# A change to a kernel

A Trainium2 kernel in raw Bass. Each change is traced through the code before it is run; then its result is given, and at the end why.

## The inputs

From the reference program:

~~~python
kernel_name = 'mk_xattn_ffn_d4_seqx_r8_f9d2dc'
~~~

The reference program's inputs, by name, type and shape:

~~~text
x: float32 [16, 128, 256]
ctx_2048: float32 [16, 128, 256]
fside_S2_0: float32 [128]
mask_SxS2_bc0: bool [128, 128]
mask_BxS2_bk0: bool [16, 128]
L0_xattn_Wq: float32 [256, 256]
L0_xattn_bq: float32 [256]
L0_xattn_Wk: float32 [64, 256]
L0_xattn_bk: float32 [64]
L0_xattn_Wv: float32 [64, 256]
L0_xattn_bv: float32 [64]
L0_xattn_Wo: float32 [256, 256]
L0_xattn_bo: float32 [256]
L0_ffn_w_gate: float32 [1024, 256]
L0_ffn_w_up: float32 [1024, 256]
L0_ffn_w_down: float32 [256, 1024]
L1_xattn_k: float32 [16, 256]
L1_ffn_w_norm: float32 [256]
L1_ffn_w_router: float32 [256, 32]
L1_ffn_w_gate: float32 [32, 256, 176]
L1_ffn_w_up: float32 [32, 256, 176]
L1_ffn_w_down: float32 [32, 176, 256]
L1_ffn_sw_gate: float32 [256, 704]
L1_ffn_sw_up: float32 [256, 704]
L1_ffn_sw_down: float32 [704, 256]
L1_ffn_w_shared_gate: float32 [256, 1]
L2_xattn_Wq: float32 [256, 256]
L2_xattn_Wk: float32 [64, 256]
L2_xattn_Wv: float32 [64, 256]
L2_xattn_Wfc: float32 [256, 256]
L2_xattn_bfc: float32 [256]
L2_ffn_Wr: float32 [16, 256]
L2_ffn_bias: float32 [16]
L2_ffn_Wg: float32 [16, 256, 128]
L2_ffn_Wu: float32 [16, 256, 128]
L2_ffn_Wd: float32 [16, 128, 256]
L2_ffn_sWg: float32 [256, 128]
L2_ffn_sWu: float32 [256, 128]
L2_ffn_sWd: float32 [128, 256]
L3_ffn_gate_kernel: float32 [256, 8]
L3_ffn_wi_0: float32 [8, 256, 256]
L3_ffn_wi_1: float32 [8, 256, 256]
L3_ffn_wo: float32 [8, 256, 256]
~~~

## The kernel

This version passes the check below. Parts that the changes do not touch are left out, as marked.

~~~python
import itertools
from contextlib import ExitStack, contextmanager
import numpy as np
import concourse.bass as bass
from concourse import mybir
P = 128
B = 16
T = B * P
D = 256
KC = D // P
H, HD = 32, 8
G = 8
R = H // G
W4 = 4 * P
LN_EPS = 1e-5
NEG = -1e30
F32 = mybir.dt.float32
BF16 = mybir.dt.bfloat16
U8 = mybir.dt.uint8
# ... lines 20 to 68 left out
class Core:
    def __init__(self, nc, ctx, dram):
        self.nc, self.ctx, self.dram = nc, ctx, dram
# ... lines 72 to 77 left out
        self.rows = nc.dram_tensor("expert_rows", (T, D), F32, kind="Internal").ap()
        self.results = nc.dram_tensor("expert_results", (MAX_SLOTS, D), F32, kind="Internal").ap()
        self.ffn_in = [ctx.enter_context(nc.semaphore(f"ffn_in{n}")) for n in range(3)]
        self.had_in = ctx.enter_context(nc.semaphore("had_in"))
        self.k_rows = nc.dram_tensor("k_rows", (B, G * HD, P), F32, kind="Internal").ap()
        self.xin_in = [ctx.enter_context(nc.semaphore(f"xin_in{r}")) for r in range(2 * RING)]
        self.gathered = [ctx.enter_context(nc.semaphore(f"gathered{r}")) for r in range(RING)]
        self.result_out = [ctx.enter_context(nc.semaphore(f"result_out{r}")) for r in range(RING)]
        self.n_xin_in, self.n_gathered = [0] * 2 * RING, [0] * RING
        self.n_result_out = 0
        self.cleared = ctx.enter_context(nc.semaphore("results_cleared"))
        self.conv_in = ctx.enter_context(nc.semaphore("conv_in"))
        self.x_out = ctx.enter_context(nc.semaphore("x_out"))
        self.experts_in = {n: ctx.enter_context(nc.semaphore(f"{n}_experts_in")) for n in ("l2f", "l3f")}
# ... lines 92 to 94 left out
        self.head_of_row = self.sb("head_of_row", [P, R])
        self.odd_head_of_row = self.sb("odd_head_of_row", [P, 2])
        self.early = ctx.enter_context(ExitStack())
# ... lines 98 to 102 left out
        self.w_all = self.sb("w_all", [P, P, 6], F32, self.early)
        self.w_mean, self.w_scale = (self.sb(n, [P, 3], F32, self.early) for n in ("w_mean", "w_scale"))
        self.w_sums = nc.dram_tensor("weight_sums", (P, 6), F32, kind="Internal").ap()
        self.sums_out, self.sums_in = (ctx.enter_context(nc.semaphore(n)) for n in ("sums_out", "sums_in"))
        self.ctxT = self.sb("ctxT_all", [P, KC, B, P], F32, self.early)
# ... lines 108 to 113 stand in the diff
        return (ctx or self.ctx).enter_context(self.nc.psum_tensor(name, shape, dt))
    def sem(self, name, ctx):
        s = ctx.enter_context(self.nc.semaphore(name))
        self.stage_sems.append(s.num)
        return s
    @contextmanager
    def stage(self):
        self.stage_sems = []
        with ExitStack() as st:
            yield st
        nums = sorted(self.stage_sems)
        first = nums[0]
        for n, following in zip(nums, nums[1:] + [-1]):
            if following != n + 1:
                self.nc.gpsimd.sem_clear(range(first, n + 1))
                first = following
    def xt(self, b):
        return self.x[:, bass.ds(b * D, D)]
def keep_busy(pe, core, out, n):
    for _ in range(n):
        pe.matmul(out[:, 0:W4].rearrange("p (r k) -> p r k", r=4), core.identb[:, :],
                  core.identb[:, :].unsqueeze(1).broadcast_to([P, 4, P]), start=True, stop=True)
# ... lines 136 to 145 left out
def normalise(dve, core, out, b):
    return dve.tensor_scalar(out, core.xt(b), core.stats[:, bass.ds(b, 1), 0], core.rstd[:, bass.ds(b, 1)],
                             ALU.subtract, ALU.mult)
def load_inputs(core):
    nc, dram = core.nc, core.dram
# ... lines 151 to 164 stand in the diff
            pool.memset(core.ident[:, :], 0.0).then_inc(const, 1)
            pool.memset(core.identb[:, :], 0.0).then_inc(const, 1)
            pool.wait_ge(const, 3)
            for m in (core.ident, core.identb):
                pool.affine_select(out=m[:, :], in_=m[:, :], compare_op=ALU.not_equal, fill=1.0, base=0,
                                   pattern=[[-1, P]], channel_multiplier=1).then_inc(const, 1)
            pool.memset(band[:, :, :], 1.0).then_inc(const, 1)
            pool.wait_ge(const, 6)
            pool.affine_select(out=band[:, :, :].rearrange("p g r -> p (g r)"), in_=band[:, :, :].rearrange("p g r -> p (g r)"), compare_op=ALU.is_ge, fill=0.0, base=0,
                               pattern=[[-HD, P // HD]], channel_multiplier=1).then_inc(const, 1)
# ... lines 175 to 180 stand in the diff
            dve.tensor_reduce(core.head_of_row[:, :], core.ident[:, :].rearrange("p (n r) -> p r n", r=R), AX.X, ALU.add)
            dve.tensor_reduce(core.odd_head_of_row[:, :], band[:, :, :].rearrange("p g (odd two) -> p odd g two", two=2),
                              AX.XY, ALU.add)
            dve.tensor_copy(core.same_block[:, :].rearrange("p (h i) -> p h i", i=HD),
# ... lines 185 to 191 stand in the diff
                row_stats(dve, core, b)
            finish_stats(dve, core)
def load_ahead(core, sp, b):
    if b < 3:
        for half in range(2):
            sp.dma_start(core.ffn_raw[b][:, half * FF:half * FF + FF],
                         core.dram[("l0f_wg", "l0f_wu", "l0f_wd")[b]][:, half * FF:half * FF + FF]).then_inc(core.ffn_in[b], 16)
    elif b == 3:
        sp.dma_start(core.had[:, :], core.dram["had"]).then_inc(core.had_in, 16)
        sp.dma_start(core.skip[:, :], core.dram["skip"].rearrange("(p a) -> p a", a=1)).then_inc(core.conv_in, 16)
    elif b < 4 + KC:
        sp.dma_start(core.ctxT[:, b - 4, :, :], core.dram["ctxT"][:, :, b - 4, :].rearrange("b p t -> p b t"))\
          .then_inc(core.conv_in, 16)
    elif b < 8:
        part = slice((b - 6) * 8, (b - 6) * 8 + 8)
        sp.dma_start(core.taps[:, part, :], core.dram["l1a_taps"][:, part, :]).then_inc(core.conv_in, 16)
def hold_experts(core, name, ctx):
    E, FE = EXPERTS[name]
    FCH = min(FE, P)
    core.experts[name] = (core.sb(f"{name}_w_gu_all", [P, E * KC * 2 * FE], F32, ctx),
                          core.sb(f"{name}_w_d_all", [FCH, E * (FE // FCH) * D], F32, ctx))
def load_experts(core, sp, name):
    w_gu_all, w_d_all = core.experts[name]
    E = EXPERTS[name][0]
    for buf, key in ((w_gu_all, "w_gu"), (w_d_all, "w_d")):
        sp.dma_start(buf[:, :].rearrange("p (e n) -> p e n", e=E), core.dram[f"{name}_{key}"]
                     .rearrange("e p c n -> p e (c n)")).then_inc(core.experts_in[name], 16)
V_STEP = P + 16
def gqa_attention(core, name, w, masked):
# ... lines 221 to 228 stand in the diff
        bias_o = sb("bias_o", [P, D])
        if masked:
            bias_q, bias_kv = sb("bias_q", [P, KC]), sb("bias_kv", [P, 1])
            pad_u8, pair_u8 = sb("pad_u8", [P, T], U8), sb("pair_u8", [P, P], U8)
            pad_neg, pair_neg = sb("pad_neg", [P, T], BF16), sb("pair_neg", [P, P], BF16)
            mask = [sb(f"mask{u}", [P, P], BF16) for u in range(2)]
        ctxT = [sb(f"ctxT{u}", [P, KC, P]) for u in range(2)]
# ... lines 236 to 239 left out
        k_head = [sb(f"k_head{u}", [P, KC, R, P]) for u in range(2)]
        v_aug = [sb(f"v_aug{u}", [P, KC * V_STEP]) for u in range(2)]
        neg_max = sb("neg_max", [P, 4, R])
        prob = [sb(f"prob{s}", [P, W4]) for s in range(8)]
        probT = [sb(f"probT{s}", [P, W4]) for s in range(8)]
        o_sb = sb("o_sb", [P, W4])
# ... lines 246 to 249 left out
        ps_s = [core.ps(f"{name}_ps_s{s}", [P, W4], F32, st) for s in range(4)]
        ps_t = [core.ps(f"{name}_ps_t{s}", [P, W4], F32, st) for s in range(2)]
        ps_o = core.ps(f"{name}_ps_o", [P, W4], F32, st)
        ps_io = core.ps(f"{name}_ps_io", [P, W4], F32, st)
        (w_in, const_done, mask_done, xn_done, xnT_put, xnT_done, q_put, q_done, kv_put, kv_done, k_out,
         k_spread, v_put, v_done, s_put, max_done, exp_done, t_put, t_done_v, t_done_a, pv_put, o_done, r_put, attn_done,
         a_put, a_done, y_put, y_read, rstd_done) = (sem(n) for n in (
             "w_in", "const_done", "mask_done", "xn_done", "xnT_put", "xnT_done", "q_put", "q_done",
             "kv_put", "kv_done", "k_out", "k_spread", "v_put", "v_done", "s_put", "max_done", "exp_done", "t_put",
# ... lines 259 to 265 stand in the diff
        by_act = () if masked else ((0, 3), (1, 1))
        def copies(b, c, j):
            to = [n for n in itertools.product(range(2), range(4)) if n <= (c, j)]
            on_act = sum(n in by_act for n in to)
            return b * (8 - len(by_act)) + len(to) - on_act, b * len(by_act) + on_act
# ... lines 271 to 279 left out
        def _(sp):
            def load_ctx(b, u):
                sp.dma_start(ctxT[u][:, :, :], dram["ctxT"][bass.ds(b, 1)].rearrange("a p c t -> p (a c) t"))\
                  .then_inc(ctx_in[u], 16)
            def keep_k(b, u):
                sp.wait_ge(kv_done, b + 1)
                sp.dma_start(core.k_rows[bass.ds(b, 1)].rearrange("a g t -> (a g) t"), kvT[u][G * HD:P, :])\
                  .then_inc(k_out, 16)
            def load_k(b, u):
                sp.wait_ge(k_out, b * 16 + 16)
                if after(b, 2):
                    sp.wait_ge(k_spread, b * 2 - 2)
                for c in range(KC):
                    rows = core.k_rows[bass.ds(b, 1), c * 32:c * 32 + 32, :].rearrange("a g t -> (a g) t")
                    sp.dma_start(kT[u][:, c, :], rows.unsqueeze(1).broadcast_to([32, R, P])).then_inc(k_in[u], 16)
            def turn(b, u):
                keep_k(b, u)
# ... lines 297 to 313 stand in the diff
            for b in range(B):
# ... lines 315 to 321 stand in the diff
                                 core.w_sums.rearrange("q n -> (q n)").partition_broadcast(P)).then_inc(core.sums_in, 16)
                load_ahead(core, sp, b)
        @block.gpsimd
        def _(pool):
            all_rstd(pool, core, rstd_done)
            for u in range(2):
                pool.memset(v_aug[u][:, :], 0.0).then_inc(const_done, 1)
# ... lines 329 to 339 stand in the diff
                if masked:
                    pool.tensor_tensor(mask[u][:, :], pair_neg[:, :], pad_neg[:, bass.ds(b * P, P)], ALU.add)\
                        .then_inc(mask_done, 1)
                pool.wait_ge(k_in[u], (b - u) * 16 + 32)
                for c in range(KC):
                    pool.tensor_tensor(k_head[u][:, c, :, :],
                                       kT[u][:, c:c + 1, :].broadcast_to([P, R, P]),
                                       core.head_of_row[:, :].unsqueeze(2).broadcast_to([P, R, P]), ALU.mult)\
                        .then_inc(k_spread, 1)
            def quantise(step):
# ... lines 350 to 353 left out
                pool.drain()
                if part == 0:
                    pool.tensor_scalar(raw, raw, core.w_scale[:, n:n + 1], MAGIC, ALU.mult, ALU.add)
                elif part == 1:
                    pool.tensor_scalar(raw, raw, MAGIC + 1.0, MAGIC - 1.0, ALU.min, ALU.max)
# ... lines 359 to 365 stand in the diff
                            quantise(step)
            else:
                over_tiles(pool, spread)
        @block.vector
        def _(dve):
# ... lines 371 to 386 left out
            def find_max(b, c, j):
                n = b * G + 4 * c + j
                dve.wait_ge(s_put, n + 1)
                dve.tensor_reduce(neg_max[:, j, :], ps_s[j][:, :].rearrange("p (r k) -> p r k", r=R),
                                  AX.X, ALU.max, negate=True).then_inc(max_done, 1)
            def copy_probT(b, c, j):
                if (c, j) in by_act:
                    return
                dve.wait_ge(t_put, b * G + 4 * c + j + 1)
# ... lines 396 to 398 left out
            def weigh(b, u):
# ... lines 400 to 403 left out
                dve.tensor_tensor(attn[u][:, :].rearrange("p (h d) -> p h d", h=H), o[:, :, 0:HD],
                                  recip[:, :].unsqueeze(2).broadcast_to([P, H, HD]), ALU.mult).then_inc(attn_done, 1)
# ... lines 406 to 410 left out
            def take_y(b):
                dve.wait_ge(y_put, b + 1)
                dve.tensor_tensor(y_sb[:, :], ps_io[:, D:2 * D], bias_o[:, :], ALU.add).then_inc(y_read, 1)
# ... lines 414 to 460 left out
            dve.wait_ge(w_in, 16 * n_loads)
# ... lines 462 to 478 left out
        def _(act):
            def copy_xnT(b):
                if after(b, 1):
                    act.wait_ge(kv_put, b + 1)
# ... lines 483 to 487 left out
            def copy_kv(b, u):
                act.wait_ge(kv_put, b + 1)
                if after(b, 2):
                    act.wait_ge(k_out, b * 16 - 16)
                    act.wait_ge(v_put, b - 1)
                if masked:
                    act.activation(kvT[u][:, :], ps_io[:, D:D + P], ACT.Identity, bias=bias_kv[:, :]).then_inc(kv_done, 1)
                else:
                    act.activation(kvT[u][:, :], ps_io[:, D:D + P], ACT.Copy).then_inc(kv_done, 1)
            def copy_q(b, u):
                act.wait_ge(q_put, b + 1)
                if after(b, 2):
                    act.wait_ge(s_put, b * G - G)
                for c in range(KC):
                    src = ps_io[:, D + c * P:D + c * P + P]
                    if masked:
                        act.activation(qT[u][:, c, :], src, ACT.Identity, bias=bias_q[:, c:c + 1]).then_inc(q_done, 1)
                    else:
                        act.activation(qT[u][:, c, :], src, ACT.Copy).then_inc(q_done, 1)
            def copy_v(b, u):
# ... lines 508 to 510 left out
                act.activation(v_places(u)[:, :, :, 0:HD],
                               ps_io[:, 0:G * HD].rearrange("p (c j d) -> p c j d", c=KC, j=4), ACT.Copy).then_inc(v_done, 1)
            def exps(b, c):
                for j in range(4):
# ... lines 515 to 518 left out
                    for r in range(R):
                        last = act.activation(prob[4 * c + j][:, r * P:r * P + P], ps_s[j][:, r * P:r * P + P], ACT.Exp,
                                              bias=neg_max[:, j, r:r + 1])
                    last.then_inc(exp_done, 1)
            def copy_probT(b, c, j):
                if (c, j) not in by_act:
                    return
                act.wait_ge(t_put, b * G + 4 * c + j + 1)
# ... lines 527 to 534 left out
            def batch(b, u):
# ... lines 536 to 542 left out
                if after(b, 1):
                    copy_o(b - 1)
                if ahead(b, 2):
                    copy_xnT(b + 2)
                    copy_kv(b + 2, u)
# ... lines 548 to 554 stand in the diff
            copy_kv(1, 1)
            over_tiles(act, batch, lead=4)
            copy_probT(B - 1, 1, 1)
            copy_o(B - 1)
        @block.tensor
        def _(pe):
            def turn_xn(b):
# ... lines 562 to 568 left out
                else:
                    pe.wait_ge(kv_done, 1)
# ... lines 571 to 573 left out
            def project_kv(b, u):
                pe.wait_ge(ctx_in[u], (b - u) * 8 + 16)
                for c in range(KC):
                    last = pe.matmul(ps_io[:, D:D + P], wkv[:, c, :], ctxT[u][:, c, :], start=(c == 0), stop=(c == KC - 1))
                last.then_inc(kv_put, 1)
            def turn_v(b, u):
                pe.wait_ge(kv_done, min(b + 2, B) if isinstance(b, int) else b + 2)
# ... lines 581 to 590 left out
            def masks(b, c, u, j):
                if not masked:
                    return
                if c == 0 and j == 0:
                    pe.wait_ge(mask_done, b + 1)
                if c or after(b, 1):
                    pe.wait_ge(exp_done, b * G + 4 * c + j - 3)
                pe.matmul(ps_s[j][:, :].rearrange("p (r k) -> p r k", r=R), core.identb[:, :],
                          mask[u][:, :].unsqueeze(1).broadcast_to([P, R, P]), start=True, stop=False)
            def scores(b, c, u):
                pe.wait_ge(k_spread, b * 2 + c + 1)
                pe.wait_ge(q_done, b * 2 + c + 1)
                for j in range(4):
                    rows = slice(32 * j, 32 * j + 32)
                    if not masked and (c or after(b, 1)):
                        pe.wait_ge(exp_done, b * G + 4 * c + j - 3)
                    pe.matmul(ps_s[j][:, :], qT[u][rows, c, :], k_head[u][rows, c, :, :].rearrange("p r k -> p (r k)"),
                              start=not masked, stop=True).then_inc(s_put, 1)
            def turn_prob(b, c, j):
                pe.wait_ge(exp_done, b * G + 4 * c + j + 1)
# ... lines 611 to 647 left out
            def project_out(b):
                pe.wait_ge(a_done, b + 1)
                pe.wait_ge(kv_done, min(b + 5, B) if isinstance(b, int) else b + 5)
# ... lines 651 to 653 left out
            def batch(b, u):
# ... lines 655 to 681 left out
                if ahead(b, 2):
                    turn_xn(b + 2)
                    project_kv(b + 2, u)
# ... lines 685 to 689 left out
                if ahead(b, 1):
                    masks(b + 1, 0, 1 - u, 2)
                turn_prob(b, 0, 2)
                turn_prob(b, 0, 3)
# ... lines 694 to 700 stand in the diff
            project_kv(1, 1)
            for j in range(4):
                masks(0, 0, 0, j)
            over_tiles(pe, batch, lead=4)
# ... lines 705 to 717 left out
def channel_attention(core, name):
    nc, dram = core.nc, core.dram
    CH, CD = 8, 16
    with core.stage() as st:
        def sb(n, shape, dt=F32):
            return core.sb(f"{name}_{n}", shape, dt, st)
        def sem(n):
            return core.sem(f"{name}_{n}", st)
        ctxT = [sb(f"ctxT{u}", [P, KC, P]) for u in range(2)]
        ctx = [sb(f"ctx{u}", [P, D]) for u in range(2)]
# ... lines 728 to 740 left out
        (const_done, xn_done, q_spread, v_done, s_put, max_done, exp_done, t_put, t_done_v, t_done_a, pv_put, o_done,
         r_put, attn_done, a_put, x_done) = (sem(n) for n in (
             "const_done", "xn_done", "q_spread", "v_done", "s_put", "max_done", "exp_done", "t_put",
             "t_done_v", "t_done_a", "pv_put", "o_done", "r_put", "attn_done", "a_put", "x_done"))
        ctx_in = [sem(f"ctx_in{u}") for u in range(2)]
        rstd_done = sem("rstd_done")
        block = st.enter_context(nc.Block())
        def ctx_loaded(eng, b, u):
            eng.wait_ge(ctx_in[u], (b - u) * 16 + 32)
        @block.sync
        def _(sp):
            def load_ctx(b, u):
                sp.dma_start(ctxT[u][:, :, :], dram["ctxT"][bass.ds(b, 1)].rearrange("a p c t -> p (a c) t"))\
                  .then_inc(ctx_in[u], 16)
                sp.dma_start(ctx[u][:, :], dram["ctx"][bass.ds(b, 1)].rearrange("a p d -> p (a d)"))\
                  .then_inc(ctx_in[u], 16)
            load_ctx(0, 0)
            load_ctx(1, 1)
            with sp.Fori(0, (B - 2) // 2) as i:
                for u in range(2):
                    sp.wait_ge(s_put, i * (2 * CH) + (u + 1) * CH)
                    sp.wait_ge(v_done, i * 2 + u + 1)
                    load_ctx(i * 2 + u + 2, u)
            load_experts(core, sp, "l3f")
        @block.gpsimd
        def _(pool):
            all_rstd(pool, core, rstd_done)
            for u in range(2):
                pool.memset(v_aug[u][:, :, :, :], 0.0).then_inc(const_done, 1)
            pool.wait_ge(const_done, 2)
            for u in range(2):
                pool.memset(v_aug[u][:, :, :, CD], 1.0).then_inc(const_done, 1)
            def spread(b, u):
                pool.wait_ge(xn_done, b + 1)
                if after(b, 2):
                    pool.wait_ge(s_put, b * CH - CH)
                pool.tensor_tensor(q_head[u][:, :, :], xn[u][:, :].unsqueeze(1).broadcast_to([P, 2, D]),
                                   core.odd_head_of_row[:, :].unsqueeze(2).broadcast_to([P, 2, D]), ALU.mult)\
                    .then_inc(q_spread, 1)
            over_tiles(pool, spread)
        @block.vector
        def _(dve):
# ... lines 783 to 795 left out
            def weigh(b, u, c):
# ... lines 797 to 803 left out
                dve.tensor_tensor(out[:, :, :, c, :], o[:, :, :, 0:CD],
                                  recip[:, :, :].unsqueeze(3).broadcast_to([P, 2, 4, CD]), ALU.mult).then_inc(attn_done, 1)
# ... lines 806 to 844 left out
        def _(act):
# ... lines 846 to 851 left out
            def exps(b, c, j):
# ... lines 853 to 856 left out
                for m in range(2):
                    last = act.activation(prob[4 * c + j][:, m * D:m * D + D], ps_s[j][:, m * D:m * D + D], ACT.Exp,
                                          bias=neg_max[:, j, m:m + 1])
# ... lines 860 to 893 left out
        def _(pe):
            def scores(b, c, u):
# ... lines 896 to 898 left out
                for m in range(2):
                    for j in range(4):
                        rows = slice(32 * j, 32 * j + 32)
# ... lines 902 to 973 left out
def hadamard_ffn(core, name):
    nc, dram = core.nc, core.dram
    with core.stage() as st:
        def sb(n, shape, dt=F32):
            return core.sb(f"{name}_{n}", shape, dt, st)
        def sem(n):
            return core.sem(f"{name}_{n}", st)
        wq, w_mean = core.w_int, core.w_mean
# ... lines 982 to 1008 left out
        (const_done, xq_done, deq_done, xqT_put, xqT_done, gate_put,
         up_put, silu_done, prod_done, mixed_done, mixT_put, mixT_done, had_put, b_scale, round_done, hq_done,
         hqT_put, hqT_done, y_put, x_done) = (sem(n) for n in (
# ... lines 1012 to 1014 left out
        rstd_done = sem("rstd_done")
        zeroed = sem("zeroed")
        block = st.enter_context(nc.Block())
        @block.sync
        def _(sp):
            sp.wait_ge(zeroed, 1)
            sp.dma_start(core.results[:, :].rearrange("(n p) d -> p n d", p=P),
                         core.zeros[:, :].unsqueeze(1).broadcast_to([P, 4 * B + 1, D])).then_inc(core.cleared, 16)
        @block.gpsimd
        def _(pool):
            all_rstd(pool, core, rstd_done)
            pool.memset(core.zeros[:, :], 0.0).then_inc(zeroed, 1)
            pool.memset(magic[:, :], MAGIC).then_inc(const_done, 1)
            def butterflies(t, u):
                pool.wait_ge(prod_done, t + 1)
                if after(t, 2):
                    pool.wait_ge(mixT_put, t - 1)
                for n, (src, dst) in enumerate(((prod[u], fly), (fly, prod[u]), (prod[u], mixed[u]))):
                    v, o = (m[:, :].rearrange("p (a two c) -> p a two c", two=2, c=P << n) for m in (src, dst))
                    if n:
                        pool.drain()
                    pool.tensor_tensor(o[:, :, 0, :], v[:, :, 0, :], v[:, :, 1, :], ALU.add)
                    last = pool.tensor_tensor(o[:, :, 1, :], v[:, :, 0, :], v[:, :, 1, :], ALU.subtract)
                last.then_inc(mixed_done, 1)
            over_tiles(pool, butterflies)
# ... lines 1040 to 1105 left out
        def _(act):
# ... lines 1107 to 1117 left out
            def copy_mixedT(t, half):
# ... lines 1119 to 1121 left out
                act.activation(mixedT[:, half * W4:half * W4 + W4], ps_t[:, :], ACT.Copy).then_inc(mixT_done, 1)
# ... lines 1123 to 1128 left out
            def copy_hqT(t, half):
# ... lines 1130 to 1132 left out
                act.activation(hqT[:, half * W4:half * W4 + W4], ps_hqT, ACT.Copy).then_inc(hqT_done, 1)
# ... lines 1134 to 1238 left out
def gated_long_conv(core, name):
    nc, dram = core.nc, core.dram
    NH, N8 = 16, 8
    COLS = B * N8 * N8
    with core.stage() as st:
        def sb(n, shape, dt=F32, c=st):
            return core.sb(f"{name}_{n}", shape, dt, c)
        def sem(n):
            return core.sem(f"{name}_{n}", st)
        ctxT, taps = core.ctxT, core.taps
        vT = sb("vT", [P, KC, B, P])
        outT = sb("outT", [P, KC, B, P])
        (xn_done, xnT_put, xnT_done, kv_done, tap_done, y_put, z_done, fold_done, gated, sum_put, skipped,
         out_put, x_done) = (sem(n) for n in (
             "xn_done", "xnT_put", "xnT_done", "kv_done", "tap_done", "y_put", "z_done", "fold_done",
             "gated", "sum_put", "skipped", "out_put", "x_done"))
        ctx_in = [sem(f"ctx_in{r}") for r in range(RING)]
        rstd_done, shift_done, weighed = (sem(n) for n in ("rstd_done", "shift_done", "weighed"))
        with ExitStack() as ph:
            xn = [sb(f"xn{u}", [P, D], F32, ph) for u in range(2)]
            ctx = [sb(f"ctx{r}", [P, D], F32, ph) for r in range(RING)]
# ... lines 1260 to 1262 left out
            ps = [core.ps(f"{name}_ps_x{u}", [P, W4], F32, ph) for u in range(2)]
# ... lines 1264 to 1266 left out
            def _(sp):
                def load(b, r):
                    if after(b, RING):
                        sp.wait_ge(weighed, b - (RING - 1))
                    sp.dma_start(ctx[r][:, :], dram["ctx"][bass.ds(b, 1)].rearrange("a p d -> p (a d)"))\
                      .then_inc(ctx_in[r], 16)
                over_ring(sp, load, B, RING)
            @block.gpsimd
            def _(pool):
                all_rstd(pool, core, rstd_done)
                def add_skip(b, u):
                    pool.wait_ge(weighed, b + 1)
                    pool.tensor_tensor(core.xt(b), core.xt(b), skip_row[u][:, :], ALU.add).then_inc(skipped, 1)
                over_tiles(pool, add_skip)
            @block.vector
            def _(dve):
# ... lines 1283 to 1286 left out
                def gate(b, r):
                    u = r % 2
                    dve.wait_ge(xn_done, b + 1)
                    dve.wait_ge(ctx_in[r], (b - r) * (16 // RING) + 16)
                    if after(b, 2):
                        dve.wait_ge(sum_put, b - 1)
                    dve.scalar_tensor_tensor(out=part[u][:, :], in0=xn[u][:, :], scalar=core.skip[:, :],
                                             in1=ctx[r][:, :], op0=ALU.mult, op1=ALU.mult).then_inc(gated, 1)
# ... lines 1295 to 1308 left out
            def _(act):
                def norm(b):
                    u = b % 2
                    if b >= 2:
                        act.wait_ge(gated, b - 1)
                        act.wait_ge(xnT_put, b - 1)
                    act.activation(xn[u][:, :], core.xt(b), ACT.Identity, bias=shift[:, b:b + 1],
                                   scale=core.rstd[:, b:b + 1]).then_inc(xn_done, 1)
                def copy_xnT(b):
                    act.wait_ge(xnT_put, b + 1)
                    act.activation(vT[:, :, b, :], ps[b % 2][:, 0:D].rearrange("p (c t) -> p c t", c=KC), ACT.Copy)\
                        .then_inc(xnT_done, 1)
                act.wait_ge(shift_done, 1)
                norm(0)
                norm(1)
                for b in range(B):
                    copy_xnT(b)
                    if b + 2 < B:
                        norm(b + 2)
            @block.tensor
            def _(pe):
                def turn(b, u):
                    pe.wait_ge(xn_done, b + 1)
                    if after(b, 2):
                        pe.wait_ge(xnT_done, b - 1)
                    for c in range(KC):
                        last = pe.transpose(ps[u][:, c * P:c * P + P], xn[u][:, c * P:c * P + P], core.ident[:, :])
                    last.then_inc(xnT_put, 1)
                def sum_blocks(b, u):
                    pe.wait_ge(gated, b + 1)
                    if after(b, 2):
                        pe.wait_ge(weighed, b - 1)
                    pe.matmul(ps_sum[u][:, 0:D], core.same_block[:, :], part[u][:, :], start=True, stop=True)\
                      .then_inc(sum_put, 1)
                def tile(b, u):
                    turn(b, u)
                    sum_blocks(b, u)
                over_tiles(pe, tile)
        with ExitStack() as ph:
# ... lines 1348 to 1350 left out
            ps = [[core.ps(f"{name}_ps_y{u}{c}", [P, COLS], F32, ph) for c in range(KC)] for u in range(2)]
            block = ph.enter_context(nc.Block())
            @block.gpsimd
            def _(pool):
                pool.wait_ge(core.conv_in, 16 * (KC + 3))
                def outer(h, u):
                    for c in range(KC):
                        i_rows = vT[:, c, :, bass.ds(h * N8, N8)].unsqueeze(2).broadcast_to([P, B, N8, N8])
                        j_rows = ctxT[:, c, :, bass.ds(h * N8, N8)].unsqueeze(3).broadcast_to([P, B, N8, N8])
                        if c == 0 and after(h, 2):
                            pool.wait_ge(y_put, h * 2 - 2)
                        pool.tensor_tensor(kv[u][:, c, :].rearrange("p (b j i) -> p b j i", b=B, i=N8),
                                           i_rows, j_rows, ALU.mult).then_inc(kv_done, 1)
                over_tiles(pool, outer, NH)
            @block.scalar
            def _(act):
                act.wait_ge(core.conv_in, 16 * (KC + 3))
                def stage(h, u):
                    if after(h, 2):
                        act.wait_ge(y_put, h * 2 - 2)
                    act.activation(tap[u][:, :], taps[:, bass.ds(h, 1), :].rearrange("p a l -> p (a l)"), ACT.Copy)\
                        .then_inc(tap_done, 1)
                over_tiles(act, stage, NH)
            @block.tensor
            def _(pe):
                def conv(h, u):
                    pe.wait_ge(tap_done, h + 1)
                    for c in range(KC):
                        pe.wait_ge(kv_done, h * 2 + c + 1)
                        if after(h, 2):
                            pe.wait_ge(z_done, h * 2 - 3 + c)
                        for n in range(2):
                            cols = slice(n * W4, n * W4 + W4)
                            for m in range(c + 1):
                                last = pe.matmul(ps[u][c][:, cols], tap[u][:, (c - m) * P:(c - m) * P + P],
                                                 kv[u][:, m, cols], start=(m == 0), stop=(m == c))
                        last.then_inc(y_put, 1)
                over_tiles(pe, conv, NH)
            @block.vector
            def _(dve):
                dve.wait_ge(core.conv_in, 16 * (KC + 3))
                def gate(h, u):
                    for c in range(KC):
                        dve.wait_ge(y_put, h * 2 + c + 1)
                        x1 = ctxT[:, c, :, bass.ds(h * N8, N8)].unsqueeze(2).broadcast_to([P, B, N8, N8])
                        if after(h, 1):
                            dve.wait_ge(fold_done, h * 2 - 1 + c)
                        dve.tensor_tensor(z[c][:, :].rearrange("p (b j i) -> p b j i", b=B, i=N8),
                                          ps[u][c][:, :].rearrange("p (b j i) -> p b j i", b=B, i=N8), x1, ALU.mult)\
                           .then_inc(z_done, 1)
                    for c in range(KC):
                        dve.wait_ge(z_done, h * 2 + c + 1)
                        dve.tensor_reduce(outT[:, c, :, bass.ds(h * N8, N8)],
                                          z[c][:, :].rearrange("p (b j i) -> p b j i", b=B, i=N8), AX.X, ALU.add)\
                           .then_inc(fold_done, 1)
                over_tiles(dve, gate, NH)
        with ExitStack() as ph:
            ps = [core.ps(f"{name}_ps_o{u}", [P, W4], F32, ph) for u in range(2)]
            block = ph.enter_context(nc.Block())
            @block.vector
            def _(dve):
                for b in range(B):
                    dve.wait_ge(out_put, b + 1)
                    dve.tensor_tensor(core.xt(b), core.xt(b), ps[b % 2][:, 0:D], ALU.add).then_inc(x_done, 1)
                    dve.drain()
                    row_stats(dve, core, b)
                finish_stats(dve, core)
            @block.tensor
            def _(pe):
                for b in range(B):
                    if b >= 2:
                        pe.wait_ge(x_done, b - 1)
                    for c in range(KC):
                        last = pe.transpose(ps[b % 2][:, c * P:c * P + P], outT[:, c, b, :], core.ident[:, :])
                    last.then_inc(out_put, 1)
LAG = 6
def moe_ffn(core, name, E, K, FE, capacity=None, shared=0, rms=False, biased=False, renorm=False, top_softmax=False,
            final=False):
    nc, dram = core.nc, core.dram
# ... lines 1430 to 1438 left out
    with core.stage() as st:
        def sb(n, shape, dt=F32):
            return core.sb(f"{name}_{n}", shape, dt, st)
        def sem(n):
            return core.sem(f"{name}_{n}", st)
        rows = sb("rows", [P, B, D])
# ... lines 1445 to 1455 left out
        before, onesb = sb("before", [P, P], BF16), sb("onesb", [P, P], BF16)
# ... lines 1457 to 1490 left out
        if biased:
            bias = sb("bias", [P, E])
# ... lines 1493 to 1509 left out
        (w_in, sw_in, const_done, row_done, xT_put, xT_done,
         l_put, l_done, max_done, e_done, chosen_done, place_put, counted, owner_done, tile_marked, row_scaled, pair_marked, time_marked, row_marked, tokens_put, tokens_done, from_done, to_done, gate_e,
         sg_put, s_silu, s_early_mul, s_mul, sd_put, sd_done, in_turned, in_copied, gu_put, e_silu, e_mul, h_turned,
         h_copied, yd_put, y_copied, added) = (sem(n) for n in (
# ... lines 1514 to 1519 left out
        row_out = sem("row_out")
        gu_in, down_in = ([sem(f"{n}{r}") for r in range(RING)] for n in ("gu_in", "down_in"))
        y_out = [sem(f"y_out{r}") for r in range(RING)]
# ... lines 1523 to 1531 left out
        got_in = [sem(f"got_in{r}") for r in range(NG)] if push else core.gathered
# ... lines 1533 to 1535 left out
        n_loads = 1 + rms + biased
        results = core.results[0:(B * K + 1 if push else NT) * P, :]
        n_const = 7 if capacity else 8
        rstd_done, normed, rescaled = (sem(n) for n in ("rstd_done", "normed", "rescaled"))
        block = st.enter_context(nc.Block())
# ... lines 1541 to 1553 left out
        def _(sp):
            sp.dma_start(router[:, :, :], dram[f"{name}_router"]).then_inc(w_in, 16)
            if biased:
                sp.dma_start(bias[:, :], dram[f"{name}_bias"].partition_broadcast(P)).then_inc(w_in, 16)
            if rms:
                sp.dma_start(norm_w[:, :], dram[f"{name}_norm_w"].partition_broadcast(P)).then_inc(w_in, 16)
            if shared:
                sp.dma_start(sw_g[:, :, :], dram[f"{name}_sw_g"]).then_inc(sw_in, 16)
                sp.dma_start(sw_u[:, :, :], dram[f"{name}_sw_u"]).then_inc(sw_in, 16)
# ... lines 1563 to 1586 left out
            for n in range(B // 4):
                sp.wait_ge(row_done, 4 * n + 4)
                sp.dma_start(core.rows[4 * n * P:4 * (n + 1) * P, :].rearrange("(t p) d -> p t d", p=P),
                             rows[:, 4 * n:4 * n + 4, :]).then_inc(row_out, 16)
# ... lines 1591 to 1685 left out
        def _(dve):
# ... lines 1687 to 1691 left out
            dve.wait_ge(w_in, 16 * n_loads)
# ... lines 1693 to 1699 left out
            def keep_logits(t):
                dve.wait_ge(l_put, t + 1)
                if biased:
                    dve.tensor_tensor(logit[:, t, :], ps_r[t % 2][:, 0:NL], bias[:, :], ALU.add).then_inc(l_done, 1)
# ... lines 1704 to 1784 left out
            with nc.allow_low_precision(reason="whole numbers under 256"):
                dve.tensor_tensor(marks[:, :, :], tile_no[:, :].unsqueeze(1).broadcast_to([P, B * K, NT]),
                                  slot_tile[:, :, :].rearrange("p t k -> p (t k)").unsqueeze(2)
                                  .broadcast_to([P, B * K, NT]), ALU.is_equal).then_inc(tile_marked, 1)
# ... lines 1789 to 2028 left out
        def _(pe):
# ... lines 2030 to 2068 left out
            pe.wait_ge(w_in, 16 * n_loads)
# ... lines 2070 to 2186 left out
STAGES = {
# ... lines 2188 to 2193 left out
    "L0A": lambda core: gqa_attention(core, "l0a", dict(
        wq="l0a_wq", wkv="l0a_wkv", wo="l0a_wo", bq="l0a_bq", bkv="l0a_bkv", bo="l0a_bo"), True),
    "L2A": lambda core: gqa_attention(core, "l2a", dict(
        wq="l2a_wq", wkv="l2a_wkv", wo="l2a_wo", bo="l2a_bo"), False),
}
HOLDS = {"L2A": "l2f", "L3A": "l3f"}
def build(nc, dram, out, stages):
    with ExitStack() as ctx:
        core = Core(nc, ctx, dram)
        core.out = out
        load_inputs(core)
        for s in stages:
            if s == "L1F":
                core.early.close()
            if s in HOLDS:
# ... lines 2209 to 2214 stand in the diff
    def chunks(w, p=P):
        w = np.asarray(w)
        return w.reshape(w.shape[0] // p, p, -1).transpose(1, 0, 2)
    def head_rows(w, order):
        w = np.asarray(w)
        return w.reshape(KC, 4, R, HD, -1).transpose(*order, 4).reshape(w.shape)
    in_group, by_head = (0, 1, 3, 2), (2, 1, 0, 3)
    ctx = np.asarray(a["ctx_2048"])
    o = {
        "x": a["x"],
        "ctx": ctx,
        "ctxT": ctx.reshape(B, P, KC, P).transpose(0, 3, 2, 1),
        "pair_mask": np.asarray(a["mask_SxS2_bc0"]),
        "pad_mask": np.asarray(a["mask_BxS2_bk0"]).reshape(T),
    }
    for s, n in (("l0a", "L0_xattn_"), ("l2a", "L2_xattn_")):
        o[f"{s}_wq"] = chunks(head_rows(a[n + "Wq"], in_group).T)
        o[f"{s}_wkv"] = chunks(np.concatenate([np.asarray(a[n + "Wv"]), np.asarray(a[n + "Wk"])]).T)
    o["l0f_wg"] = chunks(np.asarray(a["L0_ffn_w_gate"]).T).reshape(P, -1)
    o["l0f_wu"] = chunks(np.asarray(a["L0_ffn_w_up"]).T).reshape(P, -1)
    o["l0f_wd"] = chunks(np.asarray(a["L0_ffn_w_down"]).T).reshape(P, -1)
    had = np.ones((1, 1), np.float32)
    while had.shape[0] < P:
# ... lines 2238 to 2266 left out
def kernel(**inputs):
# ... lines 2268 to 2272 left out
    dram = {k[3:]: nc.dram_tensor(k, v.shape, mybir.dt.from_np(v.dtype), kind="ExternalInput").ap()
# ... lines 2274 to 2277 left out
~~~

## The check

Each version is built for the chip and then run in the instruction-level simulator with its race detector on. The run must end, and the outputs must be finite and agree with the reference within bounds. A version can fail by a data race, a semaphore race, a deadlock, NaN or inf, wrong values, a read of memory that it has not written, or a refusal by the build. The simulator fills memory that was never written with NaN and refuses most reads of bytes that still belong to an earlier tile.

## Change 1, to the kernel above

~~~diff
--- before.py
+++ after.py
@@ -108,6 +108,14 @@
         self.taps = self.sb("taps", [P, 16, D], F32, self.early)
         self.skip = self.sb("skip", [P, 1], F32, self.early)
         self.same_block = self.sb("same_block", [P, P], F32, self.early)
+        self.first = ctx.enter_context(ExitStack())
+        self.first_sb = {n: self.sb(f"l0a_{n}", shape, dt, self.first) for n, shape, dt in (
+            ("wq", [P, KC, D], F32), ("wkv", [P, KC, P], F32), ("wo", [P, KC, D], F32), ("bias_o", [P, D], F32),
+            ("bias_q", [P, KC], F32), ("bias_kv", [P, 1], F32), ("pair_u8", [P, P], U8), ("pad_u8", [P, T], U8),
+            ("pair_neg", [P, P], BF16), ("pad_neg", [P, T], BF16), ("mask0", [P, P], BF16), ("ctxT0", [P, KC, P], F32),
+            ("ctxT1", [P, KC, P], F32), ("kvT0", [P, P], F32), ("kT0", [P, KC, P], F32), ("k_head0", [P, KC, R, P], F32))}
+        self.first_sem = {n: ctx.enter_context(nc.semaphore(f"l0a_{n}")) for n in (
+            "w_in", "kv_in", "masks_in", "ctx_in0", "ctx_in1", "kv_put", "kv_done", "k_out", "k_in0", "mask_done", "k_spread")}
     def sb(self, name, shape, dt=F32, ctx=None):
         return (ctx or self.ctx).enter_context(self.nc.sbuf_tensor(name, shape, dt))
     def ps(self, name, shape, dt=F32, ctx=None):
@@ -151,14 +159,46 @@
     with core.stage() as st:
         const = core.sem("load_const", st)
         x_in = [core.sem(f"x_in{n}", st) for n in range(B // X_PART)]
+        head_done = core.sem("head_done", st)
         band = core.sb("load_band", [P, 4, R], F32, st)
+        ps_kv = core.ps("load_ps_kv", [P, W4], F32, st)
+        a, s = core.first_sb, core.first_sem
         block = st.enter_context(nc.Block())
         @block.sync
         def _(sp):
+            for u in range(2):
+                sp.dma_start(a[f"ctxT{u}"][:, :, :], dram["ctxT"][u]).then_inc(s[f"ctx_in{u}"], 16)
+                if u == 0:
+                    sp.dma_start(a["wkv"][:, :, :], dram["l0a_wkv"]).then_inc(s["kv_in"], 16)
+                    sp.dma_start(a["bias_kv"][:, :], dram["l0a_bkv"]).then_inc(s["kv_in"], 16)
+                    sp.dma_start(a["pair_u8"][:, :], dram["pair_mask"]).then_inc(s["masks_in"], 16)
+                    sp.dma_start(a["pad_u8"][:, :], dram["pad_mask"].partition_broadcast(P)).then_inc(s["masks_in"], 16)
             for n in range(B // X_PART):
                 tiles = slice(n * X_PART, (n + 1) * X_PART)
                 sp.dma_start(core.x[:, n * X_PART * D:(n + 1) * X_PART * D].rearrange("p (b d) -> p b d", b=X_PART),
                              dram["x"][tiles].rearrange("b p d -> p b d")).then_inc(x_in[n], 16)
+                if n == 0:
+                    sp.dma_start(a["wq"][:, :, :], dram["l0a_wq"]).then_inc(s["w_in"], 16)
+                    sp.dma_start(a["bias_q"][:, :], dram["l0a_bq"]).then_inc(s["w_in"], 16)
+            sp.dma_start(a["wo"][:, :, :], dram["l0a_wo"]).then_inc(s["w_in"], 16)
+            sp.dma_start(a["bias_o"][:, :], dram["l0a_bo"].partition_broadcast(P)).then_inc(s["w_in"], 16)
+        @block.tensor
+        def _(pe):
+            pe.wait_ge(s["kv_in"], 32)
+            pe.wait_ge(s["ctx_in0"], 16)
+            for c in range(KC):
+                last = pe.matmul(ps_kv[:, 0:P], a["wkv"][:, c, :], a["ctxT0"][:, c, :], start=(c == 0), stop=(c == KC - 1))
+            last.then_inc(s["kv_put"], 1)
+        @block.scalar
+        def _(act):
+            act.wait_ge(s["kv_put"], 1)
+            act.activation(a["kvT0"][:, :], ps_kv[:, 0:P], ACT.Identity, bias=a["bias_kv"][:, :]).then_inc(s["kv_done"], 1)
+            act.wait_ge(s["kv_done"], 1)
+            act.dma_start(core.k_rows[0], a["kvT0"][G * HD:P, :]).then_inc(s["k_out"], 16)
+            act.wait_ge(s["k_out"], 16)
+            for c in range(KC):
+                act.dma_start(a["kT0"][:, c, :], core.k_rows[0, c * 32:c * 32 + 32, :].unsqueeze(1).broadcast_to([32, R, P]))\
+                   .then_inc(s["k_in0"], 16)
         @block.gpsimd
         def _(pool):
             pool.memset(core.minus_half[:, :], -0.5).then_inc(const, 1)
@@ -175,6 +215,17 @@
             pool.wait_ge(const, 7)
             pool.affine_select(out=band[:, :, :].rearrange("p g r -> p (g r)"), in_=band[:, :, :].rearrange("p g r -> p (g r)"), compare_op=ALU.is_ge, fill=0.0, base=HD - 1,
                                pattern=[[HD, P // HD]], channel_multiplier=-1).then_inc(const, 1)
+            pool.wait_ge(s["masks_in"], 32)
+            pool.tensor_scalar(a["pair_neg"][:, :], a["pair_u8"][:, :], NEG, 1.0, ALU.mult, ALU.mult)
+            pool.tensor_scalar(a["pad_neg"][:, :], a["pad_u8"][:, :], NEG, 1.0, ALU.mult, ALU.mult)
+            pool.drain()
+            pool.tensor_tensor(a["mask0"][:, :], a["pair_neg"][:, :], a["pad_neg"][:, 0:P], ALU.add).then_inc(s["mask_done"], 1)
+            pool.wait_ge(head_done, 1)
+            pool.wait_ge(s["k_in0"], 32)
+            for c in range(KC):
+                pool.tensor_tensor(a["k_head0"][:, c, :, :], a["kT0"][:, c:c + 1, :].broadcast_to([P, R, P]),
+                                   core.head_of_row[:, :].unsqueeze(2).broadcast_to([P, R, P]), ALU.mult)\
+                    .then_inc(s["k_spread"], 1)
         @block.vector
         def _(dve):
             dve.wait_ge(const, 8)
@@ -185,7 +236,8 @@
                             band[:, :, :].rearrange("p g r -> p (g r)").unsqueeze(2).broadcast_to([P, P // HD, HD]))
             dve.drain()
             for rows, width in ((core.head_of_row, HD), (core.odd_head_of_row, 16)):
-                dve.tensor_scalar(rows[:, :], rows[:, :], width ** -0.5, None, ALU.mult)
+                last = dve.tensor_scalar(rows[:, :], rows[:, :], width ** -0.5, None, ALU.mult)
+            last.then_inc(head_done, 1)
             for b in range(B):
                 if b % X_PART == 0:
                     dve.wait_ge(x_in[b // X_PART], 16)
@@ -221,8 +273,12 @@
     nc, dram = core.nc, core.dram
     with core.stage() as st:
         def sb(n, shape, dt=F32):
+            if masked and n in core.first_sb:
+                return core.first_sb[n]
             return core.sb(f"{name}_{n}", shape, dt, st)
         def sem(n):
+            if masked and n in core.first_sem:
+                return core.first_sem[n]
             return core.sem(f"{name}_{n}", st)
         wq, wo = (sb(n, [P, KC, D]) for n in ("wq", "wo"))
         wkv = sb("wkv", [P, KC, P])
@@ -259,7 +315,7 @@
              "t_done_v", "t_done_a", "pv_put", "o_done", "r_put", "attn_done", "a_put", "a_done", "y_put", "y_read",
              "rstd_done"))
         ctx_in, k_in = ([sem(f"{n}{u}") for u in range(2)] for n in ("ctx_in", "k_in"))
-        n_loads = 8 if masked else 4
+        n_loads = 4
         if masked:
             sum_done, scale_done = (sem(n) for n in ("sum_done", "scale_done"))
         block = st.enter_context(nc.Block())
@@ -297,17 +353,12 @@
                 if ahead(b, 2):
                     load_ctx(b + 2, u)
                 load_k(b, u)
-            load_ctx(0, 0)
-            for buf, key in ((wkv, "wkv"), (wq, "wq"), (wo, "wo")):
-                sp.dma_start(buf[:, :, :], dram[w[key]]).then_inc(w_in, 16)
-            sp.dma_start(bias_o[:, :], dram[w["bo"]].partition_broadcast(P)).then_inc(w_in, 16)
-            if masked:
-                sp.dma_start(bias_q[:, :], dram[w["bq"]]).then_inc(w_in, 16)
-                sp.dma_start(bias_kv[:, :], dram[w["bkv"]]).then_inc(w_in, 16)
-                sp.dma_start(pair_u8[:, :], dram["pair_mask"]).then_inc(w_in, 16)
-                sp.dma_start(pad_u8[:, :], dram["pad_mask"].partition_broadcast(P)).then_inc(w_in, 16)
-            load_ctx(1, 1)
             if not masked:
+                load_ctx(0, 0)
+                for buf, key in ((wkv, "wkv"), (wq, "wq"), (wo, "wo")):
+                    sp.dma_start(buf[:, :, :], dram[w[key]]).then_inc(w_in, 16)
+                sp.dma_start(bias_o[:, :], dram[w["bo"]].partition_broadcast(P)).then_inc(w_in, 16)
+                load_ctx(1, 1)
                 over_tiles(sp, turn)
                 load_experts(core, sp, "l2f")
                 return
@@ -315,7 +366,10 @@
                 if b == 7:
                     sp.wait_ge(sum_done, 6)
                     sp.dma_start(core.w_sums[:, :], core.w_sum[:, :]).then_inc(core.sums_out, 16)
-                turn(b, b % 2)
+                if b == 0:
+                    load_ctx(2, 0)
+                else:
+                    turn(b, b % 2)
                 if b == 7:
                     sp.wait_ge(core.sums_out, 16)
                     sp.dma_start(core.w_all[:, :, :].rearrange("p q n -> p (q n)"),
@@ -329,11 +383,6 @@
             pool.wait_ge(const_done, 2)
             for u in range(2):
                 pool.memset(v_places(u)[:, :, :, HD], 1.0).then_inc(const_done, 1)
-            if masked:
-                pool.wait_ge(w_in, 16 * n_loads)
-                pool.tensor_scalar(pair_neg[:, :], pair_u8[:, :], NEG, 1.0, ALU.mult, ALU.mult)
-                pool.tensor_scalar(pad_neg[:, :], pad_u8[:, :], NEG, 1.0, ALU.mult, ALU.mult)
-                pool.drain()
             def spread(b, u):
                 if after(b, 2):
                     pool.wait_ge(s_put, b * G - G)
@@ -359,7 +408,7 @@
                 else:
                     pool.tensor_scalar(core.w_int[n][:, :], raw, -MAGIC, 1.0, ALU.add, ALU.mult)
             if masked:
-                for b in range(B):
+                for b in range(1, B):
                     spread(b, b % 2)
                     for step in range(2 * b - 18, 2 * b - 16):
                         if 0 <= step < 9:
@@ -548,7 +597,8 @@
                 copy_probT(b, 0, 3)
             act.wait_ge(w_in, 16 * n_loads)
             act.wait_ge(const_done, 4)
-            copy_kv(0, 0)
+            if not masked:
+                copy_kv(0, 0)
             copy_xnT(0)
             copy_q(0, 0)
             copy_xnT(1)
@@ -694,7 +744,8 @@
                 if ahead(b, 1):
                     masks(b + 1, 0, 1 - u, 3)
             pe.wait_ge(w_in, 16 * n_loads)
-            project_kv(0, 0)
+            if not masked:
+                project_kv(0, 0)
             turn_xn(0)
             project_q(0)
             turn_xn(1)
@@ -2209,6 +2260,8 @@
                 held = ctx.enter_context(ExitStack())
                 hold_experts(core, HOLDS[s], held)
             STAGES[s](core)
+            if s == "L0A":
+                core.first.close()
             if s in ("L2F", "L3F"):
                 held.close()
 def lay_out(np, a):
~~~

### Trace

1. Hunks in order.
 - `Core`: 16 SBUF tensors `first_sb` on a new stack `first`, and 11 semaphores `first_sem` on the outer `ctx`.
 - `load_inputs`, first hunk: `head_done`, a PSUM bank `ps_kv`, extra SP loads, and new PE and ACT programs for tile 0's K/V.
 - `load_inputs`, pool: mask conversion, `mask0`, `k_head0`. DVE: `head_done` increment.
 - `gqa_attention`: `sb`/`sem` return the early objects when masked; `n_loads = 4`.
 - SP: the initial loads run only if not masked; trip 0 becomes `load_ctx(2, 0)`.
 - Pool: mask conversion removed, spread loop starts at 1. ACT and PE: tile 0's `copy_kv` and `project_kv` are skipped when masked.
 - `build`: `core.first.close()` after L0A.

2. Shapes and space. The printed declarations match: `wq`/`wo` [P,KC,D], `wkv` [P,KC,P], `pad_neg` [P,T] BF16, `k_head` [P,KC,R,P], `ctxT` [P,KC,P]. The declarations of `kvT` and `kT` are left out; their uses `kvT[u][G * HD:P, :]` and `kT[u][:, c, :]` agree with [P,P] and [P,KC,P]. During L0A the same buffers live as before, only owned by another stack. During loading the only further SBUF is `load_band`, far smaller than the L0A stage's own buffers. `ps_kv` is 512 fp32, one bank, and it leaves with the load stage before the eight attention banks are taken. `first` is pushed after everything in `early` and closed before `early`, so nesting stays last-in first-out.

3. Load-stage K/V chain. SP brings `ctxT0` (`ctx_in0` 16), then `wkv` and `bias_kv` (`kv_in` 32). PE waits for `kv_in` 32 and `ctx_in0` 16, both full counts, then does two matmuls with `start` at c=0, and raises `kv_put` to 1. ACT waits for `kv_put`; its read of `bias_kv` is ordered through PE's `kv_in` wait. It writes `kvT0`, raises `kv_done` to 1, and waits on that before `act.dma_start(core.k_rows[0], ...)`. Is the DRAM read-back ordered? The Trainium skill's DMA page says a shared queue does not order two DMAs and that the full completion count does; `act.wait_ge(s["k_out"], 16)` supplies it. The two reads into `kT0` give `k_in0` 32. Source [32,R,P] is the shape the attention stage already uses.

4. Pool additions. `const` reaches 8 before the new waits, so DVE's `const` wait is not held behind them: no cycle. `masks_in` 32 covers both byte masks. `pair_neg` and `pad_neg` are written, then `pool.drain()`, then `mask0` reads [P,P] and `pad_neg[:, 0:P]`. Next come `head_done` 1 and `k_in0` 32, then two multiplies, `k_spread` 2. Neither ACT nor DVE waits on pool after `const`, so the chain ends.

5. Does `head_done` cover `head_of_row`, when the increment sits on the second `tensor_scalar`, for `odd_head_of_row`? The skill's PSUM page states that the VectorE queue is strict FIFO, and engine updates fire on completion. But its VectorE page warns that a following op may start before the earlier one has drained. Both ops are tiny ([P,4], then [P,2]) on one pipeline of lockstep lanes, and elements leave it in the order they entered. The earlier write leaves first. The file's `butterflies` and `exps` also raise a semaphore only on the last of several writes, so the checker's model accepts one increment for a run on a single engine. The suspicion closes with a little doubt left.

6. Semaphore lifetimes. `stage()` clears only numbers appended by `core.sem`; the early semaphores bypass that list, so `kv_done`=1, `k_out`=16 and the rest survive into L0A. `head_done` is appended and cleared, and pool, which issues the clear, waited for it. The clear loop splits ranges at gaps, so the missing numbers do no harm. L2A has `masked` false and makes its own.

7. Attention counts for the first trips.
 - `w_in`: `wq`, `bias_q`, `wo`, `bias_o` give 64 = 16*4. The unmasked path has `wkv`, `wq`, `wo`, `bias_o`, also 64.
 - SP trip 0: `load_ctx(2, 0)` overwrites `ctxT0`. Its old reader finished before `kv_put` 1, ACT's copy follows that, and the load block ends before L0A's SP starts. `ctx_in0` becomes 32, which `project_kv(2,0)` needs: (2-0)*8+16 = 32.
 - Trip 1: `keep_k` waits `kv_done` 2 from `copy_kv(1,1)`, which waits `kv_put` 2 from `project_kv(1,1)`, which needs `ctx_in1` 16, set in the load stage. `load_k(1,1)` waits `k_out` 32 = 16+16.
 - Trip 2: `load_k` waits `k_spread` 2, already met by the load stage; `kT0`'s readers have finished. Pool waits `k_in0` 2*16+32 = 64 = 32+32.
 - `copy_kv(2,0)` waits `k_out` 16 and `v_put` 1, so neither the tile-0 DMA nor `turn_v(0)` loses `kvT0`.

8. Pool from b=1. `mask_done` goes 1 to 2 at b=1, and `masks(b)` wants b+1. `k_spread` reaches 4 at b=1, and `scores(1,1)` wants 4. At b=15 it reaches 32, as wanted. Does quantisation lose a step when b=0 is skipped? Its steps are `range(2 * b - 18, 2 * b - 16)`: b=9 gives 0 and 1, b=13 gives 8; none came from b=0. The removed `w_in` wait on pool guarded only the byte masks among pool's reads, now covered by `masks_in`.

9. PSUM bank `ps_io` at the start of L0A. PE now begins with `turn_xn(0)`; its printed wait on `kv_done` 1 is satisfied at once, and no tile-0 K/V projection uses that bank in this stage any more. `copy_xnT(1)` waits `kv_put` 2, meaning `project_kv(1,1)` has finished. ACT's remaining order `copy_xnT(0)`, `copy_q(0,0)`, `copy_xnT(1)`, `copy_kv(1,1)` is unchanged against PE's. The inner lines of `turn_xn` are left out; nothing in them is altered.

10. Two queues increment `k_out` and `k_in0`: ACT in loading, SP later. Can a wait be met by a mixture? ACT has waited for `k_out` 16, and pool for `k_in0` 32, before the load block ends. SP's first increments come in the next block, so no two sources overlap. Other DMAs whose semaphores the load stage does not wait for (`wq`, `bias_q`, `wo`, `bias_o`, `ctxT1`) go to memory that lives through L0A and have persistent semaphores, each waited for at its full total.

11. Closing `first`. The last `ctxT0`, `kT0` and `kvT0` transfers are waited for through `ctx_in0`, `k_in0` and `k_out` during L0A, and L0A's block ends before the close. L2A's later writes of `k_rows[0]` follow all of these reads. Eleven semaphores stay held for the whole kernel; the total cannot be formed from the printed lines, but only `kv_in` and `masks_in` are new during L0A.

12. Weighing. No disagreeing count, cycle or unwritten read appears. The riskiest new access is SP's `load_ctx(2, 0)` over `ctxT0` without the former `kv_done` wait; the load-stage chain through `last.then_inc(s["kv_put"], 1)` and the block's end closes it. The remaining doubts are the single `head_done` increment and the left-out declaration of `kvT`. The forecast is a pass.

Verdict before the run: it passes the check (chance of passing: 86 in 100).

### Result

The version passed the check. It also gave the right result on a Trainium2 chip.

## Why change 1 passed

A near version failed with a semaphore race:

~~~text
SemaphoreRace: Pool (I-103) waits for semaphore $127 l0a_w_in >= 32, which can be met by SP (I-55) (incremented it to 16), SP (I-56) (incremented it to 32) and also by SP (I-59) (incremented it to 48), SP (I-60) (incremented it to 64): on hardware the wait may pass after either.
~~~

From that version to this one:

~~~diff
--- before.py
+++ after.py
@@ -116,5 +116,5 @@
             ("ctxT1", [P, KC, P], F32), ("kvT0", [P, P], F32), ("kT0", [P, KC, P], F32), ("k_head0", [P, KC, R, P], F32))}
         self.first_sem = {n: ctx.enter_context(nc.semaphore(f"l0a_{n}")) for n in (
-            "w_in", "kv_in", "ctx_in0", "ctx_in1", "kv_put", "kv_done", "k_out", "k_in0", "mask_done", "k_spread")}
+            "w_in", "kv_in", "masks_in", "ctx_in0", "ctx_in1", "kv_put", "kv_done", "k_out", "k_in0", "mask_done", "k_spread")}
     def sb(self, name, shape, dt=F32, ctx=None):
         return (ctx or self.ctx).enter_context(self.nc.sbuf_tensor(name, shape, dt))
@@ -172,6 +172,6 @@
                     sp.dma_start(a["wkv"][:, :, :], dram["l0a_wkv"]).then_inc(s["kv_in"], 16)
                     sp.dma_start(a["bias_kv"][:, :], dram["l0a_bkv"]).then_inc(s["kv_in"], 16)
-                    sp.dma_start(a["pair_u8"][:, :], dram["pair_mask"]).then_inc(s["w_in"], 16)
-                    sp.dma_start(a["pad_u8"][:, :], dram["pad_mask"].partition_broadcast(P)).then_inc(s["w_in"], 16)
+                    sp.dma_start(a["pair_u8"][:, :], dram["pair_mask"]).then_inc(s["masks_in"], 16)
+                    sp.dma_start(a["pad_u8"][:, :], dram["pad_mask"].partition_broadcast(P)).then_inc(s["masks_in"], 16)
             for n in range(B // X_PART):
                 tiles = slice(n * X_PART, (n + 1) * X_PART)
@@ -216,5 +216,5 @@
             pool.affine_select(out=band[:, :, :].rearrange("p g r -> p (g r)"), in_=band[:, :, :].rearrange("p g r -> p (g r)"), compare_op=ALU.is_ge, fill=0.0, base=HD - 1,
                                pattern=[[HD, P // HD]], channel_multiplier=-1).then_inc(const, 1)
-            pool.wait_ge(s["w_in"], 32)
+            pool.wait_ge(s["masks_in"], 32)
             pool.tensor_scalar(a["pair_neg"][:, :], a["pair_u8"][:, :], NEG, 1.0, ALU.mult, ALU.mult)
             pool.tensor_scalar(a["pad_neg"][:, :], a["pad_u8"][:, :], NEG, 1.0, ALU.mult, ALU.mult)
@@ -316,5 +316,5 @@
              "rstd_done"))
         ctx_in, k_in = ([sem(f"{n}{u}") for u in range(2)] for n in ("ctx_in", "k_in"))
-        n_loads = 6 if masked else 4
+        n_loads = 4
         if masked:
             sum_done, scale_done = (sem(n) for n in ("sum_done", "scale_done"))
~~~

The change moves tile 0's K/V work and the mask conversion into the load stage, where several SP loads are in flight together. The place most easily broken is Pool's early read of `pair_u8` and `pad_u8`. `pool.wait_ge(s["masks_in"], 32)` counts only those two DMAs, 16 each, so 32 can mean nothing else.

The near version put the masks on `w_in` and waited there for 32. `w_in` also receives `wq`, `bias_q`, `wo` and `bias_o`. The message lists SP I-55 and I-56 reaching 32, and I-59 and I-60 reaching 64; by the order in which SP issues its loads, these are likely the two masks, then `wq` and `bias_q`. Nothing holds back the later loads until the earlier ones land, so their increments can meet the wait while a mask is still arriving. The rule comes from the message, and the Trainium skill's DMA page supports it: two DMAs in flight on one semaphore can fill each other's count.

With the masks gone, `w_in` totals 64, and `n_loads = 4` waits for the full total. The load stage's waits for `kv_in` 32, `ctx_in0` 16, `k_out` 16 and `k_in0` 32 are for all that the load stage adds to each, the last three met before SP adds to them in L0A.

The trace in hindsight. The forecast was right. Step 4, "`masks_in` 32 covers both byte masks", with step 7's 64 = 16*4, decides it; neither says why a shared `w_in` would fail, though step 10 tests mixtures for `k_out` and `k_in0`.

Step 11's "only `kv_in` and `masks_in` are new during L0A" holds: L0A already asked for the other nine through its own `sem` calls.

Step 5 rested partly on a guess about one increment covering two DVE writes; the checker accepted it, and the chip result was right. Steps 2 and 9 rested on left-out lines for `kvT`, `kT` and `turn_xn`; the pass shows that those lines do not break the version.

To carry over. When loads move earlier and a consumer waits for part of a semaphore's total while several of its loads may still be in flight, check that every increment the wait does not count is ordered after the wait or after the increments that it counts; otherwise a partial count does not say which transfer landed.
